# A change to a kernel

A Trainium2 kernel in raw Bass. Each change is traced through the code before it is run; then its result is given, and at the end why.

## The inputs

From the reference program:

~~~python
kernel_name = 'mk_perceiver_d2_seqx_r8_9d4441'
~~~

The reference program's inputs, by name, type and shape:

~~~text
x: float32 [128, 32, 128]
ctx_1024: float32 [128, 257, 128]
L0_xattn_Wk: float32 [128, 128]
L0_xattn_Wv: float32 [128, 128]
L0_xattn_bv: float32 [128]
L0_xattn_Wq: float32 [128, 128]
L0_xattn_bq: float32 [128]
L0_xattn_Wo: float32 [128, 128]
L0_xattn_bo: float32 [128]
L0_attn_Wq: float32 [128, 128]
L0_attn_bq: float32 [128]
L0_attn_Wk: float32 [128, 128]
L0_attn_bk: float32 [128]
L0_attn_Wv: float32 [128, 128]
L0_attn_bv: float32 [128]
L0_attn_Wpos: float32 [128, 128]
L0_attn_Wf: float32 [128, 128]
L0_attn_bf: float32 [128]
L0_attn_u: float32 [16, 8]
L0_attn_v: float32 [16, 8]
L0_attn_gamma: float32 [128]
L0_attn_beta: float32 [128]
L0_ffn_Wg: float32 [128, 8]
L0_ffn_alpha: float32 [8]
L0_ffn_ln_w: float32 [8, 128]
L0_ffn_ln_b: float32 [8, 128]
L0_ffn_fc1_w: float32 [8, 128, 512]
L0_ffn_fc1_b: float32 [8, 512]
L0_ffn_fc2_w: float32 [8, 512, 128]
L0_ffn_fc2_b: float32 [8, 128]
L1_xattn_Wq: float32 [128, 128]
L1_xattn_Wk: float32 [128, 128]
L1_xattn_Wv: float32 [128, 128]
L1_xattn_Wo: float32 [128, 128]
L1_xattn_bo: float32 [128]
L1_attn_w_q: float32 [128, 128]
L1_attn_w_k: float32 [128, 32]
L1_attn_w_v: float32 [128, 32]
L1_attn_w_o: float32 [128, 128]
L1_attn_norm_w: float32 [128]
L1_ffn_router_w: float32 [8, 128]
L1_ffn_w1: float32 [8, 128, 512]
L1_ffn_w2: float32 [8, 512, 128]
~~~

## The kernel

This version passes the check below. Parts that the changes do not touch are left out, as marked.

~~~python
from contextlib import ExitStack
import numpy as np
import concourse.bass as bass
from concourse import mybir
from concourse.alu_op_type import AluOpType as ALU
F32 = mybir.dt.float32
I32 = mybir.dt.int32
U32 = mybir.dt.uint32
ACT = mybir.ActivationFunctionType
AX = mybir.AxisListType
DS = bass.ds
P = 128
# ... lines 13 to 17 left out
HALF = TILES // 2
# ... lines 19 to 85 left out
class Tile:
    def __init__(self, step, p, stage, halves=HALF, unroll=2):
        self.half, self.par, self.unroll = step + (p - stage) // unroll, (p - stage) % unroll, unroll
        self.two = self.par % 2
        self.known = isinstance(step, int)
        self.live = not self.known or 0 <= self.half < halves
# ... lines 92 to 94 left out
    def cols(self, width=P):
        return DS(self.n * width, width) if not self.known else slice(self.n * width, (self.n + 1) * width)
    def nth(self, each=1):
        return (self.n + 1) * each
    def nth_of_pair(self, each=1):
        return (self.half + 1) * each
    def past(self, back=1):
        return not self.known or self.n >= back
# ... lines 103 to 106 left out
    def before(self, back=1, each=1):
        return (self.n + 1 - back) * each
def over_tiles(eng, stages, work, halves=HALF, unroll=2):
    if unroll > 2:
        halves = halves * 2 // unroll
    lag = -(-stages // unroll)
    first = lag + 1
    for step in range(first):
        for p in range(unroll):
            work(lambda s, a=step, b=p: Tile(a, b, s, halves, unroll))
    with eng.Fori(first, halves) as step:
        for p in range(unroll):
            work(lambda s, a=step, b=p: Tile(a, b, s, halves, unroll))
    for step in range(halves, halves + lag):
        for p in range(unroll):
            work(lambda s, a=step, b=p: Tile(a, b, s, halves, unroll))
# ... lines 123 to 125 left out
class Tail:
    def __init__(self, m, name, forms, scratch=None):
        self.m, self.forms = m, forms
        self.bnst, self.mv, self.rstd = scratch or (m.bnst, m.mv, m.rstd)
        self.x_new = m.sem(name + "_x_new")
# ... lines 131 to 133 left out
        self.pool_step = m.sem(name + "_norm_step")
        self.steps = 1 + 3 * len(forms)
        self.group_rows, self.group_steps = 5, 5 * len(forms)
    def dve(self, dve, t):
        m, nc = self.m, self.m.nc
        dve.wait_ge(self.x_new, t.nth())
        nc.vector.memset(m.gate[:, 0:1], 0.0)
        nc.vector.bn_stats(self.bnst[:, t.par, :], m.X[:, t.cols()]).then_inc(self.stats_done, 1)
        dve.wait_ge(self.stats_done, t.nth())
        if t.past(2):
            dve.wait_ge(self.pool_step, t.before(2, self.steps))
        nc.vector.memset(m.gate[:, 1:2], 0.0)
        nc.vector.bn_aggr(self.mv[:, t.par, :], self.bnst[:, t.par, :]).then_inc(self.mv_ready, 1)
    def dve_all(self, dve, x_in):
        m, nc = self.m, self.m.nc
        for n in range(TILES + 1):
            if n < TILES:
# ... lines 151 to 154 left out
                nc.vector.bn_stats(self.bnst[:, n % 2, :], m.X[:, n * D:(n + 1) * D]).then_inc(self.stats_done, 1)
# ... lines 156 to 158 left out
    def pool_all(self, pool):
# ... lines 160 to 165 left out
        for out, a, b in self.forms:
            for dst, x, y, op in ((f, mv[:, :, 1], a, ALU.mult), (f, f, b, ALU.add), (out[:, :], f, C_POW, ALU.pow)):
                if step:
                    pool.wait_ge(self.pool_step, step)
                nc.gpsimd.tensor_tensor(dst, x, const(y), op).then_inc(self.pool_step, 1)
                step += 1
        nc.gpsimd.tensor_tensor(m.MEAN[:, :], mv[:, :, 0], const(C_ONES), ALU.mult).then_inc(self.pool_step, 1)
    def keep(self, dve, t):
        m, nc = self.m, self.m.nc
        dve.wait_ge(self.x_new, t.nth())
        nc.vector.memset(m.gate[:, 0:1], 0.0)
        nc.vector.bn_stats(self.bnst[:, t.par, :], m.X[:, t.cols()]).then_inc(self.stats_done, 1)
# ... lines 178 to 180 left out
    def pool_group(self, pool, g, t0, t1, negative, ratio):
# ... lines 182 to 187 left out
        work = [(neg, mv[:, :, 0], const(C_NEG), mul), (f, mv[:, :, 1], const(rows[1]), mul),
                (f, f, const(rows[2]), ALU.add), (rows[0][:, tiles], f, const(C_POW), ALU.pow),
                (neg, neg, rows[0][:, tiles], mul)]
        if ratio is not None:
            first, r = self.forms[0], ratio[:, tiles]
            work += [(r, f, rows[0][:, tiles], mul), (f, mv[:, :, 1], const(first[1]), mul),
                     (f, f, const(first[2]), ALU.add), (first[0][:, tiles], f, const(C_POW), ALU.pow),
                     (r, r, first[0][:, tiles], mul)]
        step = self.group_steps * g
        for out, x, y, op in work:
            if step:
                pool.wait_ge(self.pool_step, step)
            nc.gpsimd.tensor_tensor(out, x, y, op).then_inc(self.pool_step, 1)
            step += 1
    def pool(self, pool, t):
        m, nc = self.m, self.m.nc
        pool.wait_ge(self.mv_ready, t.nth())
        step = t.before(1, self.steps)
        if t.past():
            pool.wait_ge(self.pool_step, step)
        mv = self.mv[:, t.par, :]
        for out, a, b in self.forms:
            r = self.rstd[:, 0:1]
            for n, (dst, x, y, op) in enumerate(((r, mv[:, 1:2], a, ALU.mult), (r, r, b, ALU.add),
                                                 (out[:, t.cols(1)], r, C_POW, ALU.pow))):
                nc.gpsimd.tensor_tensor(dst, x, m.const[:, y:y + 1], op).then_inc(self.pool_step, 1)
                step = step + 1
                pool.wait_ge(self.pool_step, step)
        nc.gpsimd.tensor_tensor(m.MEAN[:, t.cols(1)], mv[:, 0:1], m.const[:, C_ONES:C_ONES + 1],
                                ALU.mult).then_inc(self.pool_step, 1)
def normed(m, out, t, factor):
    return m.nc.vector.tensor_scalar(out, m.X[:, t.cols()], m.MEAN[:, t.cols(1)], factor[:, t.cols(1)],
                                     ALU.subtract, ALU.mult)
class Chip:
    pass
def sinks(m, which):
    return {"z": (m.RZ, C_Z, C_Z + 1), "ln": (m.RN, C_LN, C_LN + 1), "rms": (m.RN, C_RMS, C_RMS + 1)}[which]
# ... lines 225 to 231 left out
def setup_pass(m):
# ... lines 233 to 238 left out
    tail = Tail(m, "setup", [sinks(m, "z")])
# ... lines 240 to 243 left out
    with nc.Block() as block:
        @block.sync
        def _(sp):
            for n in range(2):
                sp.dma_start(m.X[:, n * 2048:(n + 1) * 2048].rearrange("p (t d) -> p t d", d=D),
# ... lines 249 to 255 left out
        def _(pe):
# ... lines 257 to 260 left out
            mm(m.ps[0][:, D:D + 1], ws["Wk0"][:, :], m.cols[:, m.c_bq0:m.c_bq0 + 1], **one)
            mm(m.ps[1][:, 0:D], ws["Wv0"][:, :], ws["Wo0T"][:, :], **one).then_inc(folded, 1)
            bias = [("bv0", "Wo0T", 0), ("bv_a", "Wf", 1), (None, None, 2)]
            for n, (vec, wt, row) in enumerate(bias):
                dst = m.ps[2 + n][:, 0:D]
                if vec:
                    k = m.colidx[vec]
                    mm(dst, m.cols[:, k:k + 1].broadcast_to([D, P]), ws[wt][:, :], start=True, stop=False)
# ... lines 269 to 273 left out
        def _(dve):
            nc.vector.memset(m.ptab[:, :, :], 0.0).then_inc(zeroed, 1)
            tail.dve_all(dve, x_in)
# ... lines 277 to 291 left out
            for k, (a, b) in enumerate(((m.colidx["bq_a"], m.colidx["u"]), (m.colidx["bq_a"], m.colidx["v"]))):
                nc.vector.tensor_tensor(m.bqu[:, k:k + 1], m.cols[:, a:a + 1], m.cols[:, b:b + 1],
                                        ALU.add).then_inc(evac, 1)
        @block.gpsimd
        def _(pool):
# ... lines 297 to 299 left out
            tail.pool_all(pool)
def cross_one_head(m):
# ... lines 302 to 304 left out
    s = {n: m.sem("p1_" + n) for n in (
        "zT_ps", "zT", "q_ps", "q", "scores", "maxed", "probs", "pT_ps", "pT", "o_ps", "o", "oT_ps", "oT", "y_ps",
        "recip", "xb", "z", "z2", "z2T_ps", "z2T", "q2_ps", "q2")}
    gamma, beta = m.colidx["gamma"], m.colidx["beta"]
    tail = Tail(m, "p1", [sinks(m, "ln")])
# ... lines 310 to 312 left out
    with ExitStack() as own, nc.Block() as block:
        sb = lambda n, shape: own.enter_context(nc.sbuf_tensor("p1_" + n, shape, F32))
# ... lines 315 to 317 left out
        xb = sb("xb", [P, 2, D])
# ... lines 319 to 340 left out
        def _(pe):
            def work(n, at):
# ... lines 343 to 368 left out
                if t.live:
                    pe.wait_ge(s["oT"], t.nth())
                    if t.past():
                        pe.wait_ge(tail.x_new, t.before())
                    nc.tensor.matmul(ps[7][:, 0:D], oT[:, t.par, :], m.N0[:, :], start=True, stop=True).then_inc(s["y_ps"], 1)
# ... lines 374 to 392 left out
                if t.live:
                    pe.wait_ge(s["z"], t.nth())
                    nc.tensor.transpose(ps[0][:, 0:P], z[:, t.par, :], ident).then_inc(s["zT_ps"], 1)
# ... lines 396 to 416 left out
        def _(act):
            def work(n, at):
# ... lines 419 to 427 left out
                if t2.live:
                    nc.scalar.activation(m.QV[:, t2.cols()], ps[2][:, P:2 * P], ACT.Identity,
# ... lines 430 to 442 left out
                if t.live:
                    act.wait_ge(s["zT_ps"], t.nth())
# ... lines 445 to 447 left out
                if t2.live:
                    if t2.past(2):
                        act.wait_ge(s["q2_ps"], t2.before(2))
                    nc.scalar.activation(z2T[:, t2.par, :], ps[0][:, P:2 * P], ACT.Identity,
                                         scale=m.cols[:, gamma:gamma + 1],
                                         bias=m.cols[:, beta:beta + 1]).then_inc(s["z2T"], 1)
                t = at(5)
                if t.live:
                    act.wait_ge(s["oT_ps"], t.nth())
                    if t.past(2):
                        act.wait_ge(s["y_ps"], t.before(2))
# ... lines 459 to 469 left out
        def _(dve):
            def work(n, at):
                t = at(0)
                if t.live:
                    if t.past(2):
                        dve.wait_ge(s["zT_ps"], t.before(2))
                    normed(m, z[:, t.par, :], t, m.RZ).then_inc(s["z"], 1)
                t = at(2)
                if t.live:
# ... lines 479 to 481 left out
                    nc.vector.tensor_reduce(nmax[:, t.par:t.par + 1], ps[3 + t.par][:, 0:CTX], AX.X, ALU.max,
# ... lines 483 to 494 left out
                if t.live:
                    dve.wait_ge(s["y_ps"], t.nth())
                    dve.wait_ge(s["xb"], t.nth())
                    nc.vector.tensor_tensor(m.X[:, t.cols()], ps[7][:, 0:D], xb[:, t.par, :],
                                            ALU.add).then_inc(tail.x_new, 1)
                    tail.dve(dve, t)
                t = at(7)
                if t.live:
                    dve.wait_ge(tail.pool_step, t.nth(tail.steps))
                    if t.past(2):
                        dve.wait_ge(s["z2T_ps"], t.before(2))
                    normed(m, z2[:, t.par, :], t, m.RN).then_inc(s["z2"], 1)
            each_step(STEPS, work)
        @block.gpsimd
        def _(pool):
            def work(n, at):
                t = at(4)
                if t.live:
                    if t.past(2):
                        pool.wait_ge(tail.x_new, t.before(2))
                    nc.gpsimd.tensor_tensor(xb[:, t.par, :], m.X[:, t.cols()], m.b0[:, :], ALU.add).then_inc(s["xb"], 1)
                t = at(6)
                if t.live:
                    tail.pool(pool, t)
# ... lines 519 to 581 left out
class Routing:
# ... lines 583 to 586 left out
    def __init__(self, m, name, layer, sb, own, tail, turned_ps, logit_ps, rank_ps, o_ps, zT_ps):
        nc = m.nc
        self.m, self.tail, self.scaled = m, tail, layer == 0
        self.turned_ps, self.logit_ps, self.rank_ps = turned_ps, logit_ps, rank_ps
        self.count_ps = turned_ps[:, 0:E]
        self.o_done, self.zT_done = o_ps, zT_ps
        self.s = {n: m.sem(name + "_" + n) for n in (
            "loaded", "zT_ps", "zT", "logit_ps", "logits", "rev", "top", "sum", "carry", "rank_ps", "ranked", "prod",
# ... lines 595 to 606 left out
        self.both, self.pairs, self.sums = (part(n, [P, 2, 2 + T, E]) for n in ("both", "pairs", "sums"))
# ... lines 608 to 615 left out
        self.full, self.before = part("full", [P, E, TILES]), part("before", [P, E, E])
# ... lines 617 to 645 left out
    def pool_tail(self, pool, n):
        g, j = self.group_at(n, 1)
        if g is not None:
            self.tail.pool_group(pool, g, g * self.GROUP, (g + 1) * self.GROUP, self.negative, self.ratio)
# ... lines 650 to 666 left out
    def pe_turn(self, pe, n):
        m, s = self.m, self.s
        g, j = self.group_at(n, 2, 2)
        if g is not None:
# ... lines 671 to 678 left out
            last.then_inc(s["zT_ps"], 1)
# ... lines 680 to 727 left out
    def act_turned(self, act, n, newest):
        s = self.s
        g, j = self.group_at(n, 2, 2)
        if g is not None:
            pair = 2 * g + j
            act.wait_ge(s["zT_ps"], pair + 1)
# ... lines 734 to 738 left out
    def act_rows(self, act, n):
        m, s = self.m, self.s
        g, j = self.group_at(n, 1, 2)
        if g is not None:
            factor = m.RN if self.scaled else m.RZ
            for t in range(g * self.GROUP + 2 * j, g * self.GROUP + 2 * j + 2):
                act.wait_ge(self.tail.pool_step, self.tail.group_steps * g + self.tail.group_rows)
                m.nc.scalar.activation(
                    self.x[:, t, :, 0:D], m.X[:, t * D:(t + 1) * D].unsqueeze(1).broadcast_to([P, TOPK, D]),
# ... lines 748 to 759 left out
    def dve_begin(self, dve):
        m, nc, s, T = self.m, self.m.nc, self.s, self.GROUP
        iota = m.const[:, C_IOTA:C_IOTA + E]
        nc.vector.tensor_scalar(self.rev[:, :], iota, -1.0, float(E), ALU.mult, ALU.add).then_inc(s["rev"], 1)
# ... lines 764 to 771 left out
    def dve_logits(self, dve, n, weighed):
        s = self.s
        g, j = self.group_at(n, 4)
        if g is not None:
# ... lines 776 to 781 left out
            if self.scaled:
                dve.wait_ge(self.tail.pool_step, self.tail.group_steps * (g + 1))
# ... lines 784 to 787 left out
    def dve_choose(self, dve, n):
# ... lines 789 to 796 left out
        l, r, eq, at = self.logits[:, :, :], self.rest[:, :, :], self.same[:, :, :], self.spot[:, :]
        one, two = self.most[:, :, 0], self.most[:, :, 1]
        first, second = self.hots[:, g * T:(g + 1) * T, 0, :], self.hots[:, g * T:(g + 1) * T, 1, :]
        both, pairs, sums = self.both[:, now], self.pairs[:, now], self.sums[:, now]
        if part == 0:
            dve.wait_ge(s["logits"], g + 1)
            red(one, l, AX.X, ALU.max).then_inc(s["top"], 1)
# ... lines 804 to 808 left out
            red(at, eq, AX.X, ALU.max).then_inc(s["top"], 1)
            dve.wait_ge(s["top"], top + 4)
            tt(first, rev, each(at), ALU.is_equal).then_inc(s["top"], 1)
        if part == 1:
            dve.wait_ge(s["top"], top + 5)
            nc.vector.scalar_tensor_tensor(r, first, -3.0e38, l, ALU.mult, ALU.add).then_inc(s["top"], 1)
            dve.wait_ge(s["top"], top + 6)
            red(two, r, AX.X, ALU.max).then_inc(s["top"], 1)
# ... lines 817 to 821 left out
            red(at, eq, AX.X, ALU.max).then_inc(s["top"], 1)
        if part == 2:
# ... lines 824 to 828 left out
            tt(both[:, 2:2 + T, :], first, second, ALU.add).then_inc(s["top"], 1)
            tt(self.gap[:, g * T:(g + 1) * T], two, one, ALU.subtract)
            dve.wait_ge(s["top"], top + 12)
            tt(pairs[:, 2:2 + T, :], both[:, 2:2 + T, :], both[:, 1:1 + T, :], ALU.add).then_inc(s["sum"], 1)
            dve.wait_ge(s["sum"], 2 * g + 1)
            tt(sums[:, 2:2 + T, :], pairs[:, 2:2 + T, :], pairs[:, 0:T, :], ALU.add).then_inc(s["sum"], 1)
            dve.wait_ge(s["sum"], 2 * g + 2)
            dve.wait_ge(s["carry"], g + 1)
            tt(self.carry[:, g + 1, :], self.carry[:, g, :], sums[:, 1 + T, :], ALU.add).then_inc(s["carry"], 1)
    def dve_place(self, dve, n, weighed):
# ... lines 839 to 847 left out
        nc.vector.tensor_tensor(self.rank[:, :, :], self.rank_ps.rearrange("p (t e) -> p t e", e=E), base,
                                ALU.add).then_inc(s["ranked"], 1)
# ... lines 850 to 855 left out
        nc.vector.tensor_reduce(self.slotf[:, g % 2, :], self.prod[:, :].rearrange("p t k e -> p (t k) e"), AX.X,
                                ALU.add).then_inc(s["slotf"], 1)
    def dve_table(self, dve):
# ... lines 859 to 862 left out
        count_i, full, before, job = self.count_i, self.full, self.before, self.job
# ... lines 864 to 866 left out
        nc.vector.tensor_scalar(den[:, :], ex[:, :], 1.0, None, ALU.add).then_inc(s["step"], 1)
# ... lines 868 to 878 left out
        stages = [
# ... lines 880 to 883 left out
            lambda: red(jobs[:, :], full[:, :, :], AX.X, ALU.add),
            lambda: tt(before[:, :, :], by_expert(iota), iota.unsqueeze(1).broadcast_to([P, E, E]), ALU.is_gt),
            lambda: tt(before[:, :, :], before[:, :, :], jobs[:, :].unsqueeze(1).broadcast_to([P, E, E]), ALU.mult),
            lambda: red(first[:, :], before[:, :, :], AX.X, ALU.add),
            lambda: ts(first[:, :], first[:, :], float(P), None, ALU.mult),
            lambda: nc.vector.scalar_tensor_tensor(end[:, :], jobs[:, :], c[:, C_JOB + 1:C_JOB + 2], first[:, :],
                                                   ALU.mult, ALU.add),
# ... lines 891 to 895 left out
            lambda: red(job[:, :], upper[:, :, :], AX.X, ALU.add),
# ... lines 897 to 899 left out
            lambda: red(job[:, :], value[:, :, :], AX.X, ALU.add),
            lambda: nc.vector.scalar_tensor_tensor(m.job_row[:, :], job[:, :], spare[:, :], c[:, C_JOB:C_JOB + JOBS],
                                                   ALU.add, ALU.add),
        ]
        if scaled:
            gates = m.gates[:, :, :].rearrange("p t k -> p (t k)")
            stages += [
                lambda: tt(picked[:, :, :], picks, by_token(alpha[:, :]), ALU.mult),
                lambda: red(moved[:, :], picked[:, :, :], AX.X, ALU.add),
# ... lines 909 to 920 left out
def self_attention(m, name, relative):
    nc, ps, c = m.nc, m.ps, m.const
    s = {n: m.sem(name + "_" + n) for n in (
        "z", "zT_ps", "zT", "qk_ps", "v_ps", "q_sum", "q", "k", "v", "scores", "summed", "maxed",
        "shifted", "probs", "pT", "o_ps", "recip", "o", "oT_ps", "oT", "y_ps", "xb", "zres", "ones",
        "experts_in", "b1_ps", "scaled", "negative")}
    bd_in = [m.sem(name + "_bd_in_a"), m.sem(name + "_bd_in_b")]
    tail = Tail(m, name, [sinks(m, "z")] + ([sinks(m, "ln")] if relative else []))
    ident = c[:, C_ID:C_ID + P]
    col = lambda n: m.cols[:, m.colidx[n]:m.colidx[n] + 1]
# ... lines 931 to 933 left out
    zT_ps, oT_ps = ps[4][:, 0:P], ps[4][:, P:2 * P]
    q_ps, k_ps, q2_ps = ps[5][:, 0:P], ps[5][:, P:2 * P], ps[5][:, 2 * P:3 * P]
    v_ps, o_ps = ps[6], ps[7]
    y_ps = quad[:, 0, P:2 * P]
    FOLDS = range(36, 36 + E)
    with ExitStack() as own, nc.Block() as block:
        sb = lambda n, shape: own.enter_context(nc.sbuf_tensor(name + "_" + n, shape, F32))
# ... lines 941 to 947 left out
        o, oT, xb, zres = (sb(n, [P, 2, P]) for n in ("o", "oT", "xb", "zres"))
        negative = sb("negative", [P, TILES])
        routing = Routing(m, name + "_r", 0 if relative else 1, sb, own, tail, ps[4][:, 2 * P:4 * P], ps[7][:, 144:176],
                          ps[7][:, 192:224], s["o_ps"], s["zT_ps"])
# ... lines 952 to 963 left out
        def _(sp):
            by_rows = m.bd_dram.rearrange("s h i n -> s (h i) n")
            def work(n, at):
                t = at(2)
                if t.live:
                    if t.past(2):
                        sp.wait_ge(s["summed"], t.before(2))
                    sp.dma_start(bd[:, t.par, :].rearrange("p (b n) -> p b n", b=B4),
                                 by_rows[t.cols(B4)].rearrange("b p n -> p b n")).then_inc(bd_in[t.par], 16)
# ... lines 973 to 986 left out
        def _(pe):
            mm = nc.tensor.matmul
            def work(n, at):
                t = at(3)
                if t.live:
# ... lines 992 to 995 left out
                    if t.past(3):
                        pe.wait_ge(tail.x_new, t.before(3))
# ... lines 998 to 1026 left out
                if t.live:
# ... lines 1028 to 1030 left out
                    mm(y_ps, oT[:, t.par, :], wo, start=True, stop=True).then_inc(s["y_ps"], 1)
# ... lines 1032 to 1035 left out
                if t.live:
                    pe.wait_ge(s["z"], t.nth())
                    nc.tensor.transpose(zT_ps, z[:, t.par, :], ident).then_inc(s["zT_ps"], 1)
# ... lines 1039 to 1064 left out
        def _(act):
            def work(n, at):
# ... lines 1067 to 1075 left out
                if t.live:
                    act.wait_ge(s["oT_ps"], t.nth())
                    if t.past(2):
                        act.wait_ge(s["y_ps"], t.before(2))
                    nc.scalar.activation(oT[:, t.par, :], oT_ps, ACT.Copy).then_inc(s["oT"], 1)
                t = at(0)
                if t.live:
                    act.wait_ge(s["zT_ps"], t.nth())
                    if t.past(2):
                        act.wait_ge(s["v_ps"], t.before(2))
                    four = by_seq(zT_ps).unsqueeze(2).broadcast_to([P, B4, H4, LEN])
# ... lines 1087 to 1112 left out
                if t.live and not relative:
                    act.wait_ge(s["negative"], 2)
                    if t.past(2):
                        act.wait_ge(s["xb"], t.before(2))
                    nc.scalar.activation(zres[:, t.par, :], m.X[:, t.cols()], ACT.Identity, scale=m.RZ[:, t.cols(1)],
                                         bias=negative[:, t.cols(1)]).then_inc(s["zres"], 1)
# ... lines 1119 to 1128 left out
        def _(dve):
# ... lines 1130 to 1141 left out
            def work(n, at):
                t = at(0)
                if t.live:
                    if t.past(2):
                        dve.wait_ge(s["zT_ps"], t.before(2))
                    normed(m, z[:, t.par, :], t, m.RN).then_inc(s["z"], 1)
                t = at(3)
                if t.live:
# ... lines 1150 to 1157 left out
                    nc.vector.tensor_tensor(by_group(score[:, t.par, :]),
                                            quad[:, :, 0:P].rearrange("p g (b j) -> p g b j", b=B4), more,
                                            ALU.add).then_inc(s["summed"], 1)
# ... lines 1161 to 1163 left out
                    nc.vector.tensor_reduce(mx[:, t.par, :], by_head(score[:, t.par, :]), AX.X,
# ... lines 1165 to 1181 left out
                if t.live:
                    dve.wait_ge(s["y_ps"], t.nth())
                    dve.wait_ge(s["xb"], t.nth())
                    nc.vector.tensor_tensor(m.X[:, t.cols()], y_ps, xb[:, t.par, :], ALU.add).then_inc(tail.x_new, 1)
                    tail.keep(dve, t)
# ... lines 1187 to 1200 left out
                if relative and n == FOLDS[-1] + 1:
                    dve.wait_ge(s["b1_ps"], E)
                    nc.vector.tensor_tensor(m.bias[:, :].rearrange("p (e f) -> p e f", e=E)[:, :, D:D + FC],
                                            bias_ps.rearrange("p (e f) -> p e f", f=FC),
                                            m.b1[:, :].rearrange("p (e f) -> p e f", f=FC), ALU.add).then_inc(s["scaled"], 1)
# ... lines 1206 to 1209 left out
        def _(pool):
            def work(n, at):
# ... lines 1212 to 1220 left out
                if t.live:
                    if t.past(2):
                        pool.wait_ge(tail.x_new, t.before(2))
# ... lines 1224 to 1228 left out
                    nc.gpsimd.tensor_tensor(xb[:, t.par, :], m.X[:, t.cols()], more, ALU.add).then_inc(s["xb"], 1)
                routing.pool_scatter(pool, n, 1)
            if not relative:
# ... lines 1232 to 1234 left out
                nc.gpsimd.tensor_tensor(negative[:, :], negative[:, :], m.RZ[:, :], ALU.mult).then_inc(s["negative"], 1)
# ... lines 1236 to 1242 left out
def cross_many_heads(m):
    nc, ps, c = m.nc, m.ps, m.const
    s = {n: m.sem("p6_" + n) for n in (
        "z", "zT_ps", "zT", "q_ps", "q", "kv_ps", "kv", "k_end", "scores", "most_a", "most_b", "exp_b", "pT_ps",
        "pT_a", "pT_b", "recip", "spread_share", "spread", "o_ps", "share", "masked", "end_v",
        "halves", "oT", "y_ps", "xb", "weighted")}
# ... lines 1249 to 1251 left out
    tail = Tail(m, "p6", [sinks(m, "z"), sinks(m, "rms")])
# ... lines 1253 to 1256 left out
    kv_ps = ps[6][:, :].rearrange("p (k n) -> p k n", k=2)
    o_ps, end_ps, share_ps, misc_ps = (ps[7][:, n * P:(n + 1) * P] for n in range(4))
    with ExitStack() as own, nc.Block() as block:
        sb = lambda n, shape: own.enter_context(nc.sbuf_tensor("p6_" + n, shape, F32))
        ctxT = sb("ctxT", [P, 2, B4, LAST])
        z, zT, oT, xb = (sb(n, [P, 2, P]) for n in ("z", "zT", "oT", "xb"))
        q_all = sb("q_all", [P, 2, B4, H4, LEN])
        kv = sb("kv", [P, 2, B4, 2 * (LAST + 1)])
        kT = kv[:, :, :, 0:CTX]
        v = kv[:, :, :, CTX:CTX + LAST].rearrange("p t b (n e) -> p t b n e", n=2)
        prob = sb("prob", [P, B4, G, CTX])
        pT = sb("pT", [P, 2, G, 2 * P])
        nm, total = (sb(n, [P, 2, G]) for n in ("nm", "total"))
        recip = sb("recip", [P, 2, G])
        spread = sb("spread", [P, 2, 2, G, H4, HD])
        share, masked, halves = sb("share", [P, 2, P]), sb("masked", [P, 2, H4, P]), sb("halves", [P, 2, P])
        end_v = sb("end_v", [P, 2, P])
        y = sb("y", [P, 2, TOPK * D])
        joined = Tail(m, "p6_joined", [sinks(m, "z")], (sb("bnst", [P, 2, 6]), sb("mv", [P, 2, 2]), sb("rstd", [P, 4])))
        gates = m.gates[:, :, :].rearrange("p t k -> p (t k)")
        results = m.ys_dram[0:TOPK * TOKENS, :].rearrange("(n k) d -> n (k d)", k=TOPK)
        def seq(t, b, back=0):
            return t.unit(b, back, B4)
        def past(t, b, back):
            return t.past_unit(b, back, B4)
        def near(at, b, k):
            if b + k < 0:
                return at(4), b + k + B4
            return (at(3), b + k) if b + k < B4 else (at(2), b + k - B4)
        @block.sync
        def _(sp):
            def work(at):
                t = at(0)
                if t.live:
                    if t.past(2):
                        sp.wait_ge(joined.x_new, t.before(2))
                    sp.dma_start(y[:, t.par, :], results[t.cols(), :]).then_inc(y_in[t.par], 16)
                t = at(1)
                if t.live:
                    if t.past(2):
                        sp.wait_ge(s["kv_ps"], t.before(2, B4))
                    sp.dma_start(ctxT[:, t.par], m.ctxT_dram[:, t.cols(B4 * LAST)].rearrange(
                        "d (b k) -> d b k", k=LAST)).then_inc(ctx_in[t.par], 16)
                    if t.known and 1 <= t.n <= E:
                        load_expert(m, sp, 1, t.n - 1, experts_in)
            over_tiles(sp, E + 1, work)
            sp.wait_ge(experts_in, 16 * 2 * E)
        @block.tensor
        def _(pe):
            mm = nc.tensor.matmul
            def scores(t, b):
                pe.wait_ge(s["q"], t.nth())
                pe.wait_ge(s["kv"], seq(t, b))
                pe.wait_ge(s["k_end"], t.nth())
                if past(t, b, 1):
                    pe.wait_ge(s["exp_b"], seq(t, b, 1))
                for g in range(G):
                    rows = slice(32 * g, 32 * g + 32)
                    last = mm(scores_ps[:, g, 0:CTX], q_all[rows, t.par, b], kT[rows, t.par, b, :],
                              start=True, stop=True, tile_position=(32 * g, 0))
                last.then_inc(s["scores"], 1)
            def keys_and_values(t, b):
                pe.wait_ge(ctx_in[t.par], t.nth_of_pair(16))
                if past(t, b, 1):
                    pe.wait_ge(s["kv"], seq(t, b, 1))
                mm(ps[6][:, 0:LAST], m.w["WkT_x"][:, :], ctxT[:, t.par, b, 0:LAST], start=True, stop=True)
                for n in range(2):
                    last = mm(ps[6][:, LAST + n * P:LAST + (n + 1) * P], ctxT[:, t.par, b, n * P:(n + 1) * P],
                              m.w["WvT_x"][:, :], start=True, stop=True)
                last.then_inc(s["kv_ps"], 1)
            def turn_probs(t, b):
                pe.wait_ge(s["exp_b"], seq(t, b))
                if past(t, b, 1):
                    pe.wait_ge(s["pT_a"], seq(t, b, 1))
                    pe.wait_ge(s["pT_b"], seq(t, b, 1))
                for g in range(G):
                    for n in range(2):
                        last = nc.tensor.transpose(turned_ps[g // 2][:, g % 2, n * P:(n + 1) * P],
                                                   prob[:, b, g, n * P:(n + 1) * P], ident)
                last.then_inc(s["pT_ps"], 1)
# ... lines 1337 to 1346 stand in the diff
                    pe.wait_ge(s["masked"], seq(t, u))
                if b == 1 and at(4).live:
                    pe.wait_ge(s["end_v"], at(4).nth())
            def shares(t, b):
                pe.wait_ge(s["spread"], seq(t, b))
                nc.tensor.transpose(share_ps, spread[:, b % 2, 0].rearrange("p g h d -> p (g h d)"), ident)
                mm(end_ps[:, b * LEN:(b + 1) * LEN], spread[:, b % 2, 1].rearrange("p g h d -> p (g h d)"),
                   c[:, C_R4:C_R4 + LEN], start=True, stop=True)
            def weigh(t, b):
                pe.wait_ge(s["pT_a"], seq(t, b))
                pe.wait_ge(s["pT_b"], seq(t, b))
                for n in range(2):
                    for g in range(G):
                        last = mm(o_ps[32 * g:32 * g + 32, :], v[:, t.par, b, n, 32 * g:32 * g + 32],
                                  pT[:, b % 2, g, n * P:(n + 1) * P], start=(n == 0), stop=(n == 1),
                                  tile_position=(0, 32 * g), skip_group_check=True)
                last.then_inc(s["o_ps"], 1)
            def steps(at):
                cur, nxt, prev = at(3), at(2), at(4)
                for b in range(B4):
                    if cur.live:
                        scores(cur, b)
                    before_weighing(at, b)
                    t, u = near(at, b, -2)
                    if t.live:
                        weigh(t, u)
                    t, u = near(at, b, -1)
                    if t.live:
                        turn_probs(t, u)
                    t, u = near(at, b, 2)
                    if t.live:
                        keys_and_values(t, u)
                    before_shares(at, b)
                    t, u = near(at, b, -1)
                    if t.live:
                        shares(t, u)
                    if b == 0 and nxt.live:
                        pe.wait_ge(s["z"], nxt.nth())
# ... lines 1385 to 1395 stand in the diff
                cur = at(3)
                for b in range(B4):
                    if cur.live:
                        if past(cur, b, 4):
                            act.wait_ge(s["spread"], seq(cur, b, 4))
                            act.wait_ge(s["pT_ps"], seq(cur, b, 4))
                        if past(cur, b, 2):
                            act.wait_ge(s["recip"], seq(cur, b, 2))
                        for g in range(G):
                            if g % 2 == 0:
                                act.wait_ge(s["most_b" if g else "most_a"], seq(cur, b))
                            last = nc.scalar.activation(prob[:, b, g, :], scores_ps[:, g, 0:CTX], ACT.Exp,
                                                        bias=nm[:, b % 2, g:g + 1],
                                                        accum_out=total[:, b % 2, g:g + 1])
                        last.then_inc(s["exp_b"], 1)
                    t, u = near(at, b, -1)
                    if t.live:
                        act.wait_ge(s["pT_ps"], seq(t, u))
                        if past(t, u, 2):
                            act.wait_ge(s["o_ps"], seq(t, u, 2))
                        nc.scalar.activation(pT[:, u % 2, 0:2], turned_ps[0], ACT.Copy).then_inc(s["pT_a"], 1)
                    t, u = near(at, b, 2)
                    if t.live:
                        act.wait_ge(s["kv_ps"], seq(t, u))
                        if past(t, u, 8):
                            act.wait_ge(s["o_ps"], seq(t, u, 8))
                        nc.scalar.activation(kv[:, t.par, u, :].rearrange("p (k n) -> p k n", k=2)[:, :, 0:LAST], kv_ps,
                                             ACT.Copy).then_inc(s["kv"], 1)
            over_tiles(act, 4, steps)
        @block.vector
        def _(dve):
            heads = c[:, C_M4G:C_M4G + H4]
            def take_share(t, b):
                dve.wait_ge(s["o_ps"], seq(t, b))
                if past(t, b, 2):
                    dve.wait_ge(s["masked"], seq(t, b, 2))
                nc.vector.tensor_copy(share[:, b % 2, :], share_ps).then_inc(s["share"], 1)
            def finish(t, b):
                dve.wait_ge(s["share"], seq(t, b))
                if t.past(2):
                    dve.wait_ge(s["halves"], t.before(2))
                nc.vector.tensor_tensor(masked[:, t.par, :, b * LEN:(b + 1) * LEN], o_ps.rearrange("p (h i) -> p h i", h=H4),
                                        share[:, b % 2, :].rearrange("p (h i) -> p h i", h=H4),
                                        ALU.mult).then_inc(s["masked"], 1)
            def largest(t, b):
                dve.wait_ge(s["scores"], seq(t, b))
                if past(t, b, 2):
                    dve.wait_ge(s["exp_b"], seq(t, b, 2))
                for g, most in ((0, "most_a"), (2, "most_b")):
# ... lines 1445 to 1451 stand in the diff
                        dve.wait_ge(s["exp_b"], seq(t, u))
# ... lines 1453 to 1463 stand in the diff
                            dve.wait_ge(s["q_ps"], nxt.before(2))
                        nc.vector.tensor_scalar(zT[:, nxt.par, :], misc_ps, s0, None, ALU.mult).then_inc(s["zT"], 1)
                    if b == 2 and nxt.live:
                        dve.wait_ge(s["q_ps"], nxt.nth())
                        if nxt.past(2):
                            dve.wait_ge(s["scores"], nxt.before(2, B4))
                        nc.vector.tensor_tensor(
                            q_all[:, nxt.par],
# ... lines 1472 to 1488 stand in the diff
                        nc.vector.tensor_tensor(
                            end_v[:, prev.par, :].rearrange("p (b i) -> p b i", b=B4), end_ps.rearrange("p (b i) -> p b i", b=B4),
                            m.last_values[:, prev.cols(B4)].unsqueeze(2).broadcast_to([P, B4, LEN]),
                            ALU.mult).then_inc(s["end_v"], 1)
                    t, u = near(at, b, -1)
                    if t.live:
                        dve.wait_ge(s["pT_ps"], seq(t, u))
                        if past(t, u, 2):
                            dve.wait_ge(s["o_ps"], seq(t, u, 2))
# ... lines 1498 to 1506 stand in the diff
            def steps(at):
                cur, nxt, prev = at(3), at(2), at(4)
                for b in range(B4):
                    if b == 0 and nxt.live:
                        if nxt.past(2):
                            pool.wait_ge(s["scores"], nxt.before(2, B4))
                        ends = m.last_keys[:, nxt.cols(B4)].unsqueeze(2)
                        nc.gpsimd.tensor_tensor(kv[:, nxt.par, :, LAST:LAST + 1], ends,
                                                c[:, C_ONES:C_ONES + 1].unsqueeze(1).broadcast_to([P, B4, 1]),
                                                ALU.mult).then_inc(s["k_end"], 1)
                    done, u = near(at, b, -1)
                    if done.live:
                        pool.wait_ge(s["recip"], seq(done, u))
                        if past(done, u, 2):
                            pool.wait_ge(s["o_ps"], seq(done, u, 2))
                        nc.gpsimd.tensor_tensor(spread[:, u % 2, 0],
                                                recip[:, u % 2, :].unsqueeze(2).unsqueeze(3).broadcast_to([P, G, H4, HD]),
                                                mine, ALU.mult).then_inc(s["spread_share"], 1)
                        pool.wait_ge(s["spread_share"], seq(done, u))
                        nc.gpsimd.tensor_tensor(spread[:, u % 2, 1], spread[:, u % 2, 0],
                                                prob[:, u, :, LAST].unsqueeze(2).unsqueeze(3).broadcast_to([P, G, H4, HD]),
                                                ALU.mult).then_inc(s["spread"], 1)
                    if b == 2 and prev.live:
                        pool.wait_ge(s["masked"], seq(prev, B4 - 1))
                        nc.gpsimd.tensor_tensor(halves[:, :, :], masked[:, prev.par, 0:2, :], masked[:, prev.par, 2:4, :],
                                                ALU.add).then_inc(s["halves"], 1)
                        pool.wait_ge(s["halves"], prev.nth())
                        if prev.past(2):
                            pool.wait_ge(s["y_ps"], prev.before(2))
                        nc.gpsimd.tensor_tensor(oT[:, prev.par, :], halves[:, 0, :], halves[:, 1, :], ALU.add).then_inc(s["oT"], 1)
                    t = at(1)
                    if b == 0 and t.live:
                        pool.wait_ge(y_in[t.par], t.nth_of_pair(16))
                        y2 = y[:, t.par, :].rearrange("p (k d) -> p k d", k=TOPK)
                        nc.gpsimd.tensor_tensor(y2, y2, gates[:, t.cols(TOPK)].unsqueeze(2).broadcast_to([P, TOPK, D]),
                                                ALU.mult).then_inc(s["weighted"], 1)
                        pool.wait_ge(s["weighted"], t.nth(2) - 1)
                        nc.gpsimd.tensor_tensor(y2[:, 1, :], y2[:, 1, :], y2[:, 0, :], ALU.add).then_inc(s["weighted"], 1)
                        pool.wait_ge(s["weighted"], t.nth(2))
                        x = m.X[:, t.cols()]
                        nc.gpsimd.tensor_tensor(x, x, y2[:, 1, :], ALU.add).then_inc(joined.x_new, 1)
                    if b == 1 and prev.live:
                        if prev.past(2):
                            pool.wait_ge(tail.x_new, prev.before(2))
                        nc.gpsimd.tensor_tensor(xb[:, prev.par, :], m.X[:, prev.cols()], m.bX[:, :], ALU.add).then_inc(s["xb"], 1)
                    if b == 1 and at(5).live:
                        tail.pool(pool, at(5))
                    if b == 3 and at(1).live:
                        joined.pool(pool, at(1))
            over_tiles(pool, 5, steps)
def lay_out_experts(f):
    def first(w):
        return w.transpose(1, 0, 2).reshape(D, E * F)
    def second(w):
        return w.reshape(E, FC, P, D).transpose(2, 0, 1, 3).reshape(P, E * FC * D)
    return {
        "Wg": f["L0_ffn_Wg"], "router_T": f["L1_ffn_router_w"].T,
        "w1_0": first(f["L0_ffn_fc1_w"]), "w2_0": second(f["L0_ffn_fc2_w"]),
        "w1_1": first(f["L1_ffn_w1"]), "w2_1": second(f["L1_ffn_w2"]),
        "ln_wT": f["L0_ffn_ln_w"].T, "ln_bT": f["L0_ffn_ln_b"].T,
        "b1_T": f["L0_ffn_fc1_b"].reshape(E, FC, P).transpose(2, 0, 1).reshape(P, E * FC),
        "b2": np.tile(f["L0_ffn_fc2_b"].reshape(1, E * D), (P, 1)), "alpha": np.tile(f["L0_ffn_alpha"][None], (P, 1)),
    }
def experts(m, name, layer):
    nc, ps = m.nc, m.ps
    s = {n: m.sem(name + "_" + n) for n in ("xT_ps", "xT", "w", "h_ps", "h", "aT", "y_ps", "y", "dest", "go")}
    SETS = 8
    FIRST, SECOND, STAGES = 1, 4, 6
    HALVES = JOBS // 2
    x_in = [m.sem(name + f"_x_in{n}") for n in range(SETS)]
    scattered = [m.sem(name + f"_scattered{n}") for n in range(SETS)]
    gelu = ACT.Gelu_apprx_tanh if layer == 0 else ACT.Gelu
    ident = m.const[:, C_ID:C_ID + P]
    biased = layer == 0
    with ExitStack() as own, nc.Block() as block:
        sb = lambda n, shape: own.enter_context(nc.sbuf_tensor(name + "_" + n, shape, F32))
        x, xT, y = sb("x", [P, SETS, WIDTH]), sb("xT", [P, 2, P]), sb("y", [P, SETS, D])
        dest = own.enter_context(nc.sbuf_tensor(name + "_dest", [P, SETS], I32))
        tiny = sb("tiny", [P, 1])
        w, h, aT = (sb(n, [P, 2, F]) for n in ("w", "h", "aT"))
# ... lines 1587 to 1594 left out
        def _(sp):
            def work(at):
                t = at(0)
                if t.live:
# ... lines 1599 to 1601 left out
                    row = sp.value_load(m.job_row[0:1, t.cols(1)], min_val=0, max_val=SPARE + (E - 1) * P)
                    sp.dma_start(x[:, t.par, :], m.xs_dram[DS(row, P), :]).then_inc(x_in[t.par], 16)
            over_tiles(sp, STAGES, work, HALVES, SETS)
        @block.gpsimd
        def _(pool):
# ... lines 1607 to 1617 left out
            over_tiles(pool, STAGES, work, HALVES, SETS)
# ... lines 1619 to 1621 left out
        def _(pe):
            held = []
            def work(at):
# ... lines 1625 to 1628 left out
                if t.live:
# ... lines 1630 to 1635 left out
                    last.then_inc(s["y_ps"], 1)
# ... lines 1637 to 1652 left out
            over_tiles(pe, STAGES, work, HALVES, SETS)
        @block.scalar
        def _(act):
            def work(at):
                t = at(3)
                if t.live:
                    act.wait_ge(s["h" if biased else "h_ps"], t.nth())
                    if t.past(2):
                        act.wait_ge(s["y_ps"], t.before(2))
# ... lines 1662 to 1673 left out
            over_tiles(act, STAGES, work, HALVES, SETS)
        @block.vector
        def _(dve):
            held = []
            def work(at):
# ... lines 1679 to 1682 left out
                if t.live:
                    dve.wait_ge(s["y_ps"], t.nth())
                    if t.past(SETS):
                        dve.wait_ge(scattered[t.par], t.half * 16)
                    if biased:
                        nc.vector.tensor_tensor(y[:, t.par, :], ps[6 + t.two][:, 0:D], m.bias[:, DS(held[p], D)],
                                                ALU.add).then_inc(s["y"], 1)
# ... lines 1690 to 1699 left out
                if t.live and biased:
# ... lines 1701 to 1704 left out
                    nc.vector.tensor_tensor(by_chunk(h[:, t.two, :]), by_chunk(ps[2 + t.two][:, :]),
                                            m.bias[:, DS(held[p + SECOND - 2] + D, FC)].unsqueeze(2).broadcast_to(
                                                [P, FC, P]), ALU.add).then_inc(s["h"], 1)
            over_tiles(dve, STAGES, work, HALVES, SETS)
def combine(m, name):
# ... lines 1710 to 1713 left out
    x_new, stored = m.sem(name + "_x_new"), m.sem(name + "_stored")
    with ExitStack() as own, nc.Block() as block:
# ... lines 1716 to 1725 left out
        def _(act):
            for n in range(TILES // GROUP):
                act.wait_ge(x_new, (n + 1) * GROUP)
                act.dma_start(out[:, n * GROUP:(n + 1) * GROUP, :], m.X[:, n * GROUP * D:(n + 1) * GROUP * D].rearrange(
# ... lines 1730 to 1732 left out
        def _(dve):
            for n in range(TILES // GROUP):
                dve.wait_ge(y_in[n], 16)
                tiles = range(n * GROUP, (n + 1) * GROUP)
                for k, sem in ((0, added), (1, x_new)):
                    for t in tiles:
                        if k:
                            dve.wait_ge(added, t + 1)
                        x = m.X[:, t * D:(t + 1) * D]
                        g = t * TOPK + k
                        nc.vector.scalar_tensor_tensor(x, y[:, t, k * D:(k + 1) * D], gates[:, g:g + 1], x, ALU.mult,
                                                       ALU.add).then_inc(sem, 1)
# ... lines 1745 to 1750 left out
def build(nc, a, out, upto=99):
    m = Chip()
    m.nc = nc
    with ExitStack() as ctx:
# ... lines 1755 to 1763 left out
        sb = lambda name, shape, dt=F32: ctx.enter_context(nc.sbuf_tensor("sb_" + name, shape, dt))
# ... lines 1765 to 1768 left out
        m.X = sb("X", [P, TILES * D])
        m.MEAN, m.RZ, m.RN = sb("MEAN", [P, TILES]), sb("RZ", [P, TILES]), sb("RN", [P, TILES])
# ... lines 1771 to 1785 left out
        m.cols, m.rows = sb("cols", [P, len(COLS)]), sb("rows", [1, 3 * D])
# ... lines 1787 to 1789 left out
        m.setup_loads = [(m.const[:, :], a["const"]), (m.cols[:, :], a["cols"]), (m.rows[:, :], a["rows"])]
# ... lines 1791 to 1816 left out
def lay_out(i):
    f = {k: np.asarray(v) for k, v in i.items()}
    ctx = f["ctx_1024"]
    a = {
# ... lines 1821 to 1826 left out
        "cols": np.stack([f["L0_xattn_bq"], f["L0_xattn_bv"], f["L0_attn_bv"], f["L0_attn_bq"], f["L0_attn_bk"],
# ... lines 1828 to 1850 left out
~~~

## The check

Each version is built for the chip and then run in the instruction-level simulator with its race detector on. The run must end, and the outputs must be finite and agree with the reference within bounds. A version can fail by a data race, a semaphore race, a deadlock, NaN or inf, wrong values, a read of memory that it has not written, or a refusal by the build. The simulator fills memory that was never written with NaN and refuses most reads of bytes that still belong to an earlier tile.

## Change 1, to the kernel above

~~~diff
--- before.py
+++ after.py
@@ -1337,10 +1337,10 @@
             def before_weighing(at, b):
                 if b == 1 and at(2).live:
                     pe.wait_ge(s["zT"], at(2).nth())
-                if b == 2 and at(2).live:
+                if b == 0 and at(5).live:
+                    pe.wait_ge(tail.x_new, at(5).nth())
+                if b == 3 and at(2).live:
                     pe.wait_ge(s["q"], at(2).nth())
-                if b == 3 and at(4).live:
-                    pe.wait_ge(tail.x_new, at(4).nth())
             def before_shares(at, b):
                 t, u = near(at, b, -2)
                 if t.live:
@@ -1385,11 +1385,11 @@
                         nc.tensor.transpose(misc_ps, z[:, nxt.par, :], ident).then_inc(s["zT_ps"], 1)
                     if b == 1 and nxt.live:
                         mm(misc_ps, m.w["WqT_x"][:, :], zT[:, nxt.par, :], start=True, stop=True).then_inc(s["q_ps"], 1)
-                    if b == 2 and prev.live:
+                    if b == 3 and prev.live:
                         pe.wait_ge(s["oT"], prev.nth())
                         mm(misc_ps, oT[:, prev.par, :], m.w["WoT_x"][:, :], start=True, stop=False)
                         mm(misc_ps, end_v[:, prev.par, :], m.w["WoT_x"][:, :], start=False, stop=True).then_inc(s["y_ps"], 1)
-            over_tiles(pe, 4, steps)
+            over_tiles(pe, 5, steps)
         @block.scalar
         def _(act):
             def steps(at):
@@ -1445,7 +1445,7 @@
                     nc.vector.tensor_reduce(nm[:, b % 2, g:g + 2], scores_ps[:, g:g + 2, 0:CTX], AX.X, ALU.max,
                                             negate=True).then_inc(s[most], 1)
             def steps(at):
-                cur, nxt, prev = at(3), at(2), at(4)
+                cur, nxt, prev, gone = at(3), at(2), at(4), at(5)
                 for b in range(B4):
                     t, u = near(at, b, -1)
                     if t.live:
@@ -1453,11 +1453,11 @@
                         if past(t, u, 2):
                             dve.wait_ge(s["spread_share"], seq(t, u, 2))
                         nc.vector.reciprocal(recip[:, u % 2, :], total[:, u % 2, :]).then_inc(s["recip"], 1)
-                    if b == 0 and nxt.live:
-                        dve.wait_ge(joined.pool_step, nxt.nth(joined.steps))
-                        if nxt.past(2):
-                            dve.wait_ge(s["zT_ps"], nxt.before(2))
-                        normed(m, z[:, nxt.par, :], nxt, m.RZ).then_inc(s["z"], 1)
+                    if b == 0 and gone.live:
+                        dve.wait_ge(s["y_ps"], gone.nth())
+                        dve.wait_ge(s["xb"], gone.nth())
+                        nc.vector.tensor_tensor(m.X[:, gone.cols()], misc_ps, xb[:, gone.par, :],
+                                                ALU.add).then_inc(tail.x_new, 1)
                     if b == 1 and nxt.live:
                         dve.wait_ge(s["zT_ps"], nxt.nth())
                         if nxt.past(2):
@@ -1472,17 +1472,17 @@
                             misc_ps.rearrange("p (b i) -> p b i", i=LEN).unsqueeze(2).broadcast_to([P, B4, H4, LEN]),
                             heads.unsqueeze(1).unsqueeze(3).broadcast_to([P, B4, H4, LEN]),
                             ALU.mult).then_inc(s["q"], 1)
-                    if b == 3 and prev.live:
-                        dve.wait_ge(s["y_ps"], prev.nth())
-                        dve.wait_ge(s["xb"], prev.nth())
-                        nc.vector.tensor_tensor(m.X[:, prev.cols()], misc_ps, xb[:, prev.par, :],
-                                                ALU.add).then_inc(tail.x_new, 1)
                     if cur.live:
                         largest(cur, b)
                     t, u = near(at, b, -2)
                     if t.live:
                         take_share(t, u)
                         finish(t, u)
+                    if b == 0 and nxt.live:
+                        dve.wait_ge(joined.pool_step, nxt.nth(joined.steps))
+                        if nxt.past(2):
+                            dve.wait_ge(s["zT_ps"], nxt.before(2))
+                        normed(m, z[:, nxt.par, :], nxt, m.RZ).then_inc(s["z"], 1)
                     if b == 1 and prev.live:
                         if prev.past(2):
                             dve.wait_ge(s["y_ps"], prev.before(2))
@@ -1498,9 +1498,9 @@
                         nc.vector.tensor_copy(pT[:, u % 2, 2:4], turned_ps[1]).then_inc(s["pT_b"], 1)
                     if b == 1 and at(1).live:
                         joined.dve(dve, at(1))
-                    if b == 3 and prev.live:
-                        tail.dve(dve, prev)
-            over_tiles(dve, 4, steps)
+                    if b == 0 and gone.live:
+                        tail.dve(dve, gone)
+            over_tiles(dve, 5, steps)
         @block.gpsimd
         def _(pool):
             mine = c[:, C_M4P:C_M4P + H4].unsqueeze(1).unsqueeze(3).broadcast_to([P, G, H4, HD])
~~~

### Trace

1. Hunks in order.
 - PE `before_weighing`: the `s["q"]` wait moves from b==2 to b==3. The `tail.x_new` wait moves from b==3 on at(4) to b==0 on at(5).
 - PE `steps`: the y matmuls into `misc_ps` move from b==2 to b==3. `over_tiles(pe, 4` becomes 5.
 - DVE `steps`: adds `gone = at(5)`.
 - DVE b==0: the z block leaves this place, and the X update (reads `misc_ps` and `xb`, increments `tail.x_new`) stands there for `gone`.
 - DVE b==3: the old X update is removed. The z block is re-placed at b==0 after `finish`.
 - DVE end: `tail.dve(prev)` at b==3 becomes `tail.dve(gone)` at b==0. The stage count becomes 5.

2. Does the stage count cover at(5)? `lag = -(-5 // 2)` = 3, first = 4. In the last step, halves+2, p=0 gives half = halves+2+(0-5)//2 = halves-1 with par 1, which is the last tile. In the loop, step >= 4 gives at(5) half >= 1, so `past(2)`, which is always true there, is right. At(1) with p=1 has half = step <= halves-1. Every tile is visited once.

3. The X update for `gone`. PE does y for tile n at b==3 of the slot where n is at(4). In the next slot n is at(5), and DVE waits `s["y_ps"]` `gone.nth()` and `s["xb"]` `gone.nth()`. Pool made xb at b==1 of the preceding slot. Pool's next xb write has the other parity, and same-parity reuse waits `tail.x_new` `prev.before(2)`. So xb holds the right tile.

4. Can the new b==0 order deadlock? PE b==0 runs scores(cur,0), then waits x_new(gone). DVE b==0 first needs exp_b(prev,3), whose scores PE issued in the previous slot, then y_ps(gone), also already issued. It then increments x_new, and largest(cur,0) needs only scores(cur,0). PE continues with weigh(prev,2), DVE does take_share and finish, `masked` frees PE's shares, and then z frees PE's transpose. For z, `joined.pool_step` comes from pool b==3 of the previous slot, which depends on nothing in this DVE slot. No cycle.

5. Does `tail.dve(gone)` arrive in time for pool? `tail.pool(pool, at(5))` runs at pool b==1 and waits `mv_ready` `t.nth()`. DVE supplies it at the end of b==0 in that slot. That b==0 needs pT_ps(prev,3), issued by PE at b==0 without needing pool b==1. The wait `t.before(2, self.steps)` concerns a tile two slots older. It closes without a cycle.

6. The bytes of `misc_ps` in the new rotation: z transpose (b==0), read into zT by DVE (b==1), q matmul (b==1), read by DVE (b==2), y matmul (b==3), read by DVE (next b==0). PE waits zT at b==1, q at b==3 and x_new at the next b==0, each before the next write of those columns. Same-byte reuse is ordered.

7. The bank is wider than those bytes. The line `o_ps, end_ps, share_ps, misc_ps = (ps[7][:, n * P:(n + 1) * P] for n in range(4))` puts all four in ps[7]: 4 x 128 fp32 = 2048 bytes, one bank. The Trainium skill's PSUM page says that a TensorE write and a VectorE read of one bank and quadrant collide even on disjoint columns, and are to be guarded by bank. So each PE write into ps[7] must be checked against each DVE read.

8. Question: what holds PE's weigh at b==2 behind DVE's q read? Take step 1, p=1: at(3) has half 0, par 0, tile 0; at(2) has half 0, par 1, tile 1. At b==1 PE ends with the q matmul of tile 1, incrementing `q_ps` to 2. DVE b==2 waits `q_ps` 2 and then reads `misc_ps` into `q_all`, incrementing `q` to 2. PE b==2 runs:
 - scores(tile 0, 2): waits q >= 1 (tile 0, not tile 1), kv 3, k_end 1, exp_b 2.
 - before_weighing(b==2): now nothing. The old wait for q >= 2 stood here.
 - weigh(tile 0, 0), from near(-2): waits `pT_a` >= 1 and `pT_b` >= 1, then writes `o_ps` in ps[7].

9. Does any of those waits imply the q read transitively? `pT_b` 1 is DVE's copy for near(-1) at b==1, so it precedes the q read in DVE's own order. `pT_a` 1 is ACT's copy at b==1, which waits only PE's `pT_ps`. `exp_b` 2 depends on `most_a`/`most_b` of unit 1, DVE work of b==1. `kv` 3 is an ACT evacuation. `k_end` 1 is pool work of an earlier slot. None comes after DVE's b==2 read.

10. Is the opposite order possible, with the read held until weigh is over? The q read waits only `q_ps`, and before it DVE does the reciprocal after exp_b unit 2. take_share and finish, which wait `o_ps` and come later, do not hold it. So read and write are unordered both ways. The read covers 128 partitions and weigh writes `o_ps[32 * g:32 * g + 32, :]` for all four g, so every quadrant is shared.

11. The other b==2 write, shares(tile 0, 1), follows `pe.wait_ge(s["masked"], seq(t, u))` for unit 0. DVE's finish of unit 0 stands after the q read in its FIFO, so that one is ordered. The hole is exactly the weigh.

12. The other bank pairs. zT read against weigh at b==1: closed by the zT wait in before_weighing. y read against weigh at b==0: closed by x_new at(5). take_share and finish against the next weigh: closed by `masked`. The end_v read follows finish(prev,3), and PE waits `end_v` before its next ps[7] write. Only q lost its guard, and it does so in every slot with nxt and cur live.

13. Values would be right if the accesses missed each other: `start` clears flags, not the bytes of `misc_ps`. The z block's later place, operand forms and shapes are otherwise legal; nothing grows in space.

14. Weighing. The moved q wait leaves DVE's read of `misc_ps` and PE's weigh into `o_ps` unordered in one PSUM bank, first with tile 1's q and tile 0's weigh. No deadlock or stale operand was found to come earlier. The forecast is a data race of the bank-conflict kind. What remains uncertain is whether the detector flags the pair if, in the simulated timing, scores(cur,2) happens to delay weigh past the read.

Verdict before the run: it fails with a data race (chance of passing: 17 in 100).

### Result

The version failed with a data race.

~~~text
PsumBankConflict: PSUM bank conflict (core 0): PE WRITE(bank7) and the earlier DVE READ(bank7) both use PSUM bank 7, partitions 0-31, and nothing orders them: the earlier instruction is DVE instruction #1268 and engine PE is only synchronized with DVE instructions through #1262.
Prior Instruction I-14338 : DVE TensorTensor wait:S[p6_q_ps]>=2 out=[dt.float32@p6_q_all_set+512:[[1024, 128], [1, 512]]] in=[dt.float32@bank7_set+384:[[512, 128], [32, 4], [0, 4], [1, 32]], dt.float32@sb_const_set+144:[[1097, 128], [0, 4], [1, 4], [0, 32]]] op=AluOpType.mult  update:S[p6_q]++1
Current Instruction I-12139 :  PE Matmult wait:S[p6_pT_b]>=1 out=[dt.float32@bank7_set:[[512, 32], [1, 128]]] in=[dt.float32@p6_pT_set:[[2048, 128], [1, 128]], dt.float32@p6_kv_set+257:[[4112, 128], [1, 32]]] start_tensor_calc=True stop_tensor_calc=False tile_size=(128, 32) tile_position=(0, 0) 
~~~

## Trying a fix

Step 8 found this fault. Instruction #1268 is DVE's `misc_ps` read into `q_all`, after `q_ps` 2; PE's Matmult with `pT_b` 1 is `weigh(tile 0, 0)`, in the same bank 7, and PE is synchronized only through #1262. The `s["q"]` wait must return to b==2.

~~~diff
--- before.py
+++ after.py
@@ -1340,5 +1340,5 @@
                 if b == 0 and at(5).live:
                     pe.wait_ge(tail.x_new, at(5).nth())
-                if b == 3 and at(2).live:
+                if b == 2 and at(2).live:
                     pe.wait_ge(s["q"], at(2).nth())
             def before_shares(at, b):
~~~

PE's b==2 weigh then follows DVE's q read, and the b==3 y matmul still follows it in PE order. DVE's read needs only `q_ps`, issued at b==1, and work from units already scored, so no cycle appears. The moved y, X update and z keep their places, with the `tail.x_new` wait before b==0's weigh. A second fault hidden behind the first, likely in a left-out line or a drain step, is the remaining risk. Chance of passing: 89 in 100.

The patched version passed the check.

The pass confirms that ordering the q read before b==2's weigh suffices in the simulator; the patched version was not run on a chip. It is a cure, with no order beyond what the shared bank needs. It gives up only the later q wait. The forecast's "needs only `q_ps`" and "work from units already scored" leave out `joined.dve(dve, at(1))`, earlier in DVE's order, which waits for Pool's `joined.x_new`; no cycle follows.

## Why change 1 failed

The rule comes from the Trainium skill's PSUM page: two engines' accesses to one bank and quadrant must be ordered, even on disjoint columns. Before the change `pe.wait_ge(s["q"], at(2).nth())` stood at b==2, ahead of weigh; at its new place only `masked` orders a b==2 write, and that is the later shares.

On a chip (not run) the skill page says overlapping accesses raise `PSUM_COLLISION` and can corrupt a read; whether these two overlap depends on timing.

The trace in hindsight. The first forecast was right, and for the real cause. Steps 8 and 9 decided it: they name the pair and show that no wait of that weigh covers the read.

Step 10 is false in "exp_b unit 2": at b==2 `near(at, b, -1)` gives unit 1, whose wait value is 2. The conclusion stands, since that reciprocal still does not hold the read behind weigh. Step 4's "needs only scores(cur,0)" leaves out that `largest` also waits for `exp_b` of the unit two before it, from tile 1 on; DVE's reciprocal has by then waited for a later `exp_b`, so no cycle comes of it.

The result settles step 14's doubt about the detector: it reports the missing order between the pair. The pass of the patched version supports steps 2 to 6 on the new stage count and rotation in the simulator, with the q wait at b==2 rather than at step 6's b==3. No second fault showed.

To carry over. When a wait is moved later among PE's steps, list every PE write to the same PSUM bank and quadrants between its old and new places, not just writes to the same columns, and check that each is still ordered after the other engine's access, by an earlier wait of PE or through a chain of waits.
